# A change to a kernel

A Trainium2 kernel in raw Bass. Each change is traced through the code before it is run; then its result is given, and at the end why.

## The inputs

The reference program's inputs, by name, type and shape:

~~~text
x: float32 [4, 256, 256]
fside_BxSxS_0: float32 [4, 256, 256]
cond_512: float32 [4, 64]
L0_cond_w: float32 [256]
L0_cond_u: float32 [256]
L0_attn_W: float32 [256, 256]
L0_attn_g1: float32 [16]
L0_attn_g2: float32 [16]
L0_attn_g3: float32 [16]
L0_cond2_w: float32 [256]
L0_cond2_u: float32 [256]
L0_ffn_weight: bfloat16 [256, 256]
L0_ffn_bias: bfloat16 [256]
L1_cond_w: float32 [256]
L1_cond_u: float32 [256]
L1_attn_w_q: float32 [256, 256]
L1_attn_w_k: float32 [256, 256]
L1_attn_w_v: float32 [256, 256]
L1_attn_w_o: float32 [256, 256]
L1_cond2_w: float32 [256]
L1_cond2_u: float32 [256]
L1_ffn_w1: float32 [1024, 256]
L1_ffn_w2: float32 [256, 1024]
~~~

## The kernel

This version passes the check below. Parts that the changes do not touch are left out, as marked.

~~~python
from contextlib import ExitStack
import numpy as np
import concourse.bass as bass
from concourse import mybir
ALU = mybir.AluOpType
ACT = mybir.ActivationFunctionType
AX = mybir.AxisListType.X
F32 = mybir.dt.float32
BF16 = mybir.dt.bfloat16
FP8 = mybir.dt.float8e4
P = 128
B, T, C = 4, 256, 256
HALF = C // P
TT = T // P
SEG = HALF * T
N = B * SEG
H, D = 16, 16
SLOT = 32
CH = 4
PAIRS = H // 2
LAYERS = 4
HID = 4 * C
# ... lines 23 to 28 left out
QSCALE = float(D) ** -0.5
# ... lines 30 to 47 left out
def build(nc, xT_d, kT_d, vec_d, cond_d, gains_d, gcol_d, attn0_d, ffn0_d, bias0_d, attn1_d, w1_d, w2_d,
          ident_d, rope_d, out_d):
    ctx = ExitStack()
    with ctx:
        def sb(name, shape, dt=F32):
            return ctx.enter_context(nc.sbuf_tensor(name, shape, dt))
        S = {n: ctx.enter_context(nc.semaphore(n)) for n in LOADS + STEPS}
        xT = sb("xT", [P, N])
        kT = sb("kT", [P, N])
        sg = sb("sg", [P, N])
# ... lines 58 to 60 left out
        G = [sb(f"G{l}", [P, N]) for l in range(LAYERS)]
        EU = [sb(f"EU{i}", [P, N]) for i in range(2)]
        DT = [sb(f"DT{i}", [P, N + 8]) for i in range(2)]
        RING = 2
        mv = sb("mv", [P, RING, SEG])
# ... lines 66 to 68 left out
        db = sb("db", [P, RING, SEG])
        vec = sb("vec", [P, 2, LAYERS, HALF])
        cond = sb("cond", [P, B, 64])
# ... lines 72 to 78 left out
        ident = sb("ident", [P, P])
        identb = sb("identb", [P, P], BF16)
# ... lines 81 to 94 left out
        kp = sb("kp", [P, 2, 2 * TT * H, SLOT])
        TP = [sb(f"TP{i}", [P, CH, T]) for i in range(4)]
        E = sb("E", [P, 4, 2, 2 * T])
        vt = sb("vt", [P, 3, TT * H, 2 * D])
        rsum = sb("rsum", [P, 2, 4, TT])
        rrec = sb("rrec", [P, 4, 4, TT])
        ytmp = sb("ytmp", [P, TT, 4, D])
        yc = sb("yc", [P, 2, T])
        ytok = sb("ytok", [P, TT, C])
        yT = sb("yT", [P, HALF, T])
# ... lines 105 to 114 stand in the diff
        qTb = [bfv[:, 0], bfv[:, 1]]
        kTb = [bfv[:, 2], bfv[:, 3]]
        rot1 = [nf[:, i, :].rearrange("p (h d) -> p h d", d=D) for i in range(2)]
        rot2 = [nb[:, i, :].rearrange("p (h d) -> p h d", d=D) for i in range(2)]
        w1a = G[0][:, :].rearrange("p (h n c) -> p h n c", h=HALF, n=4)
        otile = G[1][:, 0:2 * C].rearrange("p (i c) -> p i c", i=2)
        xq8 = nf[:, 0, :].bitcast(FP8)
        y8 = mv[:, :, :].rearrange("p r c -> p (r c)").bitcast(BF16).rearrange("p (b c) -> p b c", b=B)
        w1f = ek[:, :]
# ... lines 124 to 134 stand in the diff
        hqT = [kT[:, HID + i * HID // 2:HID + (i + 1) * HID // 2].bitcast(BF16) for i in range(2)]
        PS = ctx.enter_context(nc.psum_tensor("PS", [P, 4, 512], F32))
        PM = ctx.enter_context(nc.psum_tensor("PM", [P, 2, 512], F32))
        PO = ctx.enter_context(nc.psum_tensor("PO", [P, 2, 512], F32))
        def seg(b, lo=0, n=SEG):
            return slice(b * SEG + lo, b * SEG + lo + n)
# ... lines 141 to 144 left out
        def wkv_slot(p):
            return {0: 0, 3: 1, 6: 2}.get(p % PAIRS, -1)
        def wkv_step(p):
            return B + 3 * (p // PAIRS) + wkv_slot(p)
        def vt_col(buf, row):
            return vt[:, buf, row, :]
# ... lines 151 to 158 stand in the diff
            for b in range(B):
                sp.dma_start(kT[:, seg(b)], kT_d[:, seg(b)]).then_inc(S[f"ld_k{b}"], 16)
                if b == 0:
                    sp.dma_start(cond[:], cond_d.partition_broadcast(P)).then_inc(S["ld_cond"], 16)
                    sp.dma_start(vec[:], vec_d).then_inc(S["ld_vec"], 16)
            for b in range(B):
                sp.dma_start(xT[:, seg(b)], xT_d[:, seg(b)]).then_inc(S[f"ld_x{b}"], 16)
            sp.dma_start(w0[:], attn0_d).then_inc(S["ld_attn0"], 16)
            sp.dma_start(ident[:], ident_d).then_inc(S["ld_ident"], 16)
# ... lines 168 to 171 left out
            sp.dma_start(rope[:], rope_d).then_inc(S["ld_rope"], 16)
            sp.wait_ge(S["a_done"], B)
# ... lines 174 to 178 left out
            for t in range(B * TT):
                sp.wait_ge(S["res_done"], t + 1)
                sp.dma_start(out_d[t * P:(t + 1) * P, :], otile[:, t % 2, :]).then_inc(S[f"stored{t % 2}"], 16)
# ... lines 182 to 184 left out
        def _(pool):
# ... lines 186 to 193 left out
            def wkv(n):
# ... lines 195 to 199 left out
                if n < B:
                    nc.gpsimd.tensor_tensor(mv[:, r], m, vf[:, seg(b)], ALU.mult).then_inc(S["mv_done"], 1)
# ... lines 202 to 206 left out
                if n >= B:
                    link(nc.gpsimd.tensor_tensor(nf[:, r], nf[:, r], nb[:, r], ALU.add))
                    nc.gpsimd.tensor_tensor(nf[:, r], nf[:, r], mv[:, r], ALU.add).then_inc(S["num_ready"], 1)
            def v_rows(b):
                pool.wait_ge(S["k0_done"], b + 1)
                if b >= 2:
                    pool.wait_ge(S["pv0_done"], CH * (b - 1))
                nc.gpsimd.tensor_tensor(vt[:, b % 2, :, 0:D], kp[:, b % 2, 0:TT * H, 0:D],
                                        gains[:, 2, None, :].broadcast_to([P, TT * H, D]),
                                        ALU.mult).then_inc(S["v0_done"], 1)
# ... lines 217 to 219 left out
            nc.gpsimd.tensor_scalar(fb[:], cth[:], 0.05, 0.45, ALU.mult, ALU.add).then_inc(S["decay_ready"], 1)
            link(nc.gpsimd.tensor_scalar(dtf[:], cth[:], 0.25, 0.75, ALU.mult, ALU.add))
            pool.wait_ge(S["decay_exp"], 2)
            for l in range(LAYERS):
                nc.gpsimd.tensor_tensor(dec[:, l], dw[:, l, None, :].broadcast_to([P, B, HALF]),
                                        dtf[:, :, None].broadcast_to([P, B, HALF]),
                                        ALU.mult).then_inc(S["decay_ready"], 1)
            decay_zero(0)
            nc.gpsimd.memset(kp[:, 0], 0.0).then_inc(S["pads_set"], 1)
# ... lines 229 to 232 left out
            nc.gpsimd.memset(kp[:, 1], 0.0).then_inc(S["pads_set"], 1)
# ... lines 234 to 249 left out
            pool.wait_ge(S["pv0_done"], B * CH)
# ... lines 251 to 276 left out
        def _(act):
            nc.scalar.preload_act_table_set("exp_and_others")
            def tanh(s, b):
                if s == 0:
                    act.wait_ge(S[f"ld_x{b}"], 16)
                else:
                    act.wait_ge(S["x_done"], B * (s - 1) + b + 1)
                if s == 1:
                    act.wait_ge(S["proj0_done"], b + 1)
                if s == 2:
                    act.wait_ge(S["xq8_done"], b + 1)
                if s == 3:
                    act.wait_ge(S["vproj_done"], b + 1)
                nc.scalar.activation(sg[:, seg(b)], xT[:, seg(b)], ACT.Tanh, scale=0.5).then_inc(S["tanh_done"], 1)
            def eu(l):
                if l >= 2:
                    act.wait_ge(S["den_ready"], B * (l - 1))
                for h in range(HALF):
                    nc.scalar.activation(halves(EU[l % 2])[:, :, h, :], halves(kT)[:, :, h, :], ACT.Exp,
                                         bias=vec[:, 1, l, h:h + 1]).then_inc(S["eu_done"], 1)
            def wkv(n):
                l, b, r = wkv_at(n)
                act.wait_ge(S["den_ready"], n + 1)
                nc.scalar.activation(df[:, r], df[:, r], ACT.Ln, bias=lnmin[:]).then_inc(S["ln_done"], 1)
                act.wait_ge(S["ln_done"], n + 1)
                nc.scalar.activation(df[:, r], df[:, r], ACT.Exp, scale=-1.0).then_inc(S["rec_done"], 1)
            def decay_wide(l):
# ... lines 304 to 306 left out
                nc.scalar.activation(DT[l % 2][:, 0:N].rearrange("p (s t) -> p s t", t=T),
                                     dec[:, l].rearrange("p b h -> p (b h)")[:, :, None]
                                     .broadcast_to([P, B * HALF, T]), ACT.Copy).then_inc(S["decay_wide"], 1)
            for b in range(B):
                act.wait_ge(S[f"ld_k{b}"], 16)
                nc.scalar.activation(ek[:, seg(b)], kT[:, seg(b)], ACT.Exp).then_inc(S["ek_raw"], 1)
                if b == 0:
                    act.wait_ge(S["ld_vec"], 16)
                    nc.scalar.activation(ew[:], vec[:, 0], ACT.Exp).then_inc(S["decay_exp"], 1)
                    act.wait_ge(S["decay_exp"], 1)
                    nc.scalar.activation(dw[:], ew[:], ACT.Exp, scale=-1.0).then_inc(S["decay_exp"], 1)
                    act.wait_ge(S["cond_sum"], 1)
                    nc.scalar.activation(cth[:], csum[:], ACT.Tanh, scale=0.5).then_inc(S["cond_tanh"], 1)
# ... lines 320 to 328 left out
            def rms(b):
# ... lines 330 to 333 left out
                nc.scalar.activation(sq, PM[:, 0, :], ACT.Square).then_inc(S["sq0_done"], 1)
# ... lines 335 to 338 left out
                nc.scalar.activation(rs[:], ss[:], ACT.Ln, scale=1.0 / D, bias=epsc[:]).then_inc(S["rs0_done"], 1)
                act.wait_ge(S["rs0_done"], 2 * b + 1)
                nc.scalar.activation(rs[:], rs[:], ACT.Exp, scale=-0.5).then_inc(S["rs0_done"], 1)
            def kT_copy(b):
                act.wait_ge(S["ktr0_done"], b + 1)
                if b >= 2:
                    act.wait_ge(S["qk0_done"], PAIRS * (b - 1))
                nc.scalar.activation(TP[b % 2][:], PM[:].rearrange("p k (c t) -> p (k c) t", t=T),
                                     ACT.Copy).then_inc(S["kT0_done"], 1)
            def yT_copy(b, turned, used, done):
# ... lines 349 to 351 left out
                nc.scalar.activation(yT[:], PM[:, 1, :].rearrange("p (h t) -> p h t", h=HALF),
                                     ACT.Copy).then_inc(S[done], 1)
            def rows_copy(q, ready, used, done):
# ... lines 355 to 357 left out
                nc.scalar.activation(yc[:, q % 2], PO[:, q % 2, 0:T], ACT.Copy).then_inc(S[done], 1)
# ... lines 359 to 363 left out
            for p in range(SLOTS0):
                b, j = divmod(p, PAIRS)
                if p < B * PAIRS:
# ... lines 367 to 369 left out
                    nc.scalar.activation(E[:, p % 4], PS[:, 2 * (p % 2):2 * (p % 2) + 2, :], ACT.Exp,
                                         bias=negc[:]).then_inc(S["e0_done"], 1)
# ... lines 372 to 390 left out
            for b in range(B):
                tanh(1, b)
            for b in range(B):
                act.wait_ge(S["ffn0_done"], b + 1)
                nc.scalar.activation(y8[:, b], PS[:, b, :], ACT.Copy, scale=sc8[:, 5:6]).then_inc(S["y8_done"], 1)
            def weight_round(n):
                act.wait_ge(S["wscale_done"], 1)
# ... lines 398 to 413 stand in the diff
                    bb = b + 2
                    if bb == 0:
                        act.wait_ge(S["pv0_done"], B * CH)
                    act.wait_ge(S["vproj_done"], bb + 1)
                    if bb >= 3:
# ... lines 419 to 425 stand in the diff
                    act.wait_ge(S["qtr_done"], bb + 1)
                    if bb >= 2:
                        act.wait_ge(S["mx_mm_done"], PAIRS * (bb - 1))
                    nc.scalar.activation(qTb[bb % 2], PM[:].rearrange("p k (c t) -> p (k c) t", t=T),
                                         ACT.Copy).then_inc(S["qTb_done"], 1)
                if j == 3 and b + 2 < B:
# ... lines 432 to 476 stand in the diff
            def link(ins):
                count[0] += 1
                ins.then_inc(S["dve_chain"], 1)
                dve.wait_ge(S["dve_chain"], count[0])
            def gate(n):
                l, b, r = wkv_at(n)
                if n < B:
                    link(nc.vector.tensor_tensor(nf[:, r], nf[:, r], nb[:, r], ALU.add))
                    dve.wait_ge(S["mv_done"], n + 1)
                    link(nc.vector.tensor_tensor(nf[:, r], nf[:, r], mv[:, r], ALU.add))
# ... lines 487 to 489 left out
                nc.vector.scalar_tensor_tensor(G[l][:, seg(b)], df[:, r], 1e8, nf[:, r], ALU.min, ALU.mult).then_inc(S["gate_ready"], 1)
            def wkv(n):
                l, b, r = wkv_at(n)
                m = EU[l % 2][:, seg(b)]
                if l == 0:
# ... lines 495 to 498 left out
                    nc.vector.tensor_tensor(ekv[:, seg(b)], ek[:, seg(b)], vf[:, seg(b)],
                                            ALU.mult).then_inc(S["ekv_done"], 1)
# ... lines 501 to 516 left out
            def gated(s, b):
                dve.wait_ge(S["tanh_done"], B * s + b + 1)
                dve.wait_ge(S["gate_ready"], B * s + b + 1)
                nc.vector.scalar_tensor_tensor(sg[:, seg(b)], sg[:, seg(b)], 1.0, G[s][:, seg(b)], ALU.add,
                                               ALU.mult).then_inc(S["a_done"], 1)
            def normed(b):
                dve.wait_ge(S["sq0_done"], b + 1)
                nc.vector.tensor_reduce(ss[:], sq.rearrange("p (h d) -> p h d", d=D), AX, ALU.add).then_inc(S["ss0_done"], 1)
# ... lines 525 to 529 left out
                nc.vector.tensor_tensor(kp[:, b % 2, 0:TT * H, 0:D], PM[:, 0, :].rearrange("p (h d) -> p h d", d=D),
                                        rs[:, :, None].broadcast_to([P, TT * H, D]),
                                        ALU.mult).then_inc(S["k0_done"], 1)
            def q_scaled(b):
                dve.wait_ge(S["kT0_done"], b + 1)
                if b >= 2:
                    dve.wait_ge(S["qk0_done"], PAIRS * (b - 1))
                nc.vector.tensor_scalar(TP[2 + b % 2][:], TP[b % 2][:], gq[:], None,
                                        ALU.mult).then_inc(S["qT0_done"], 1)
            def residual(done, n, s, b):
                dve.wait_ge(S[done], n)
                nc.vector.tensor_tensor(xT[:, seg(b)], PM[:, 1, :], xT[:, seg(b)], ALU.add).then_inc(S["x_done"], 1)
            dve.wait_ge(S["ld_cond"], 16)
            nc.vector.tensor_reduce(csum[:], cond[:], AX, ALU.add).then_inc(S["cond_sum"], 1)
# ... lines 544 to 549 left out
            nc.vector.tensor_scalar(negc[:], gmax[:], -(D ** 0.5), None, ALU.mult).then_inc(S["gains_done"], 1)
# ... lines 551 to 562 left out
            def v_over_sums(q):
# ... lines 564 to 568 left out
                rows = vt[:, b % 2].rearrange("p (v h) e -> p v h e", v=TT)[:, :, 4 * c:4 * c + 4, :]
                nc.vector.tensor_tensor(rows[:, :, :, D:2 * D], rows[:, :, :, 0:D],
                                        rrec[:, q % 4].rearrange("p g v -> p v g")[:, :, :, None]
                                        .broadcast_to([P, TT, 4, D]), ALU.mult).then_inc(S["vcols_done"], 1)
            def group_out(q):
                b, c = divmod(q, CH)
                rows = PO[:, q % 2, T:2 * T].rearrange("p (u g e) -> p u g e", u=TT, g=4)
# ... lines 576 to 583 left out
                nc.vector.tensor_tensor(ytok[:, :, c * 64:(c + 1) * 64].rearrange("p u (g d) -> p u g d", g=4),
                                        rows[:, :, :, D:2 * D], ytmp[:], ALU.add).then_inc(S["y0_done"], 1)
# ... lines 586 to 611 left out
            for b in range(B):
                gated(1, b)
                dve.wait_ge(S["a_done"], B + b + 1)
                link(nc.vector.tensor_reduce(pm[:, b:b + 1], sg[:, seg(b)], AX, ALU.max, apply_absolute_value=True))
            nc.vector.tensor_reduce(sc8[:, 1:2], pm[:], AX, ALU.max).then_inc(S["xmax_done"], 1)
# ... lines 617 to 623 left out
            for b in range(B):
                nc.vector.tensor_scalar(xq8[:, seg(b)], sg[:, seg(b)], sc8[:, 7:8], None,
                                        ALU.mult, saturate=False).then_inc(S["xq8_done"], 1)
            for b in range(B):
# ... lines 628 to 631 left out
                nc.vector.tensor_tensor(xT[:, seg(b)], xT[:, seg(b)], y8[:, b], ALU.add).then_inc(S["x_done"], 1)
            def rotary(b, u):
                ps = PM[:, u, :].rearrange("p (h d) -> p h d", d=D)
                dve.wait_ge(S["qkproj_done"], TT * b + u + 1)
                if b >= 1:
                    dve.wait_ge(S["qkp_done"], 2 * (TT * (b - 1) + u + 1))
                rows, hd = 2 * H, D // 2
                link(nc.vector.tensor_tensor(rot1[u], ps, rope[:, u, 0, None, :].broadcast_to([P, rows, D]), ALU.mult))
                link(nc.vector.tensor_tensor(rot2[u][:, :, 0:hd], ps[:, :, hd:D],
                                             rope[:, u, 1, None, 0:hd].broadcast_to([P, rows, hd]), ALU.mult))
                nc.vector.tensor_tensor(rot2[u][:, :, hd:D], ps[:, :, 0:hd],
                                        rope[:, u, 1, None, hd:D].broadcast_to([P, rows, hd]),
                                        ALU.mult).then_inc(S["rope_done"], 1)
            def negmax(n):
                b, j = divmod(n, PAIRS)
                dve.wait_ge(S["mx_mm_done"], n + 1)
# ... lines 648 to 654 stand in the diff
                rows = PO[:, q % 2, T:2 * T].rearrange("p (u g e) -> p u g e", u=TT, g=4)
                dve.wait_ge(S["turned1_done"], q + 1)
                link(nc.vector.reciprocal(rrec[:, q % 4].rearrange("p g u -> p u g"), rows[:, :, :, D]))
                if b >= 1 and c == 0:
                    dve.wait_ge(S["ytr1_done"], b)
                nc.vector.tensor_tensor(ytok[:, :, c * 64:(c + 1) * 64].rearrange("p u (g d) -> p u g d", g=4),
                                        rows[:, :, :, 0:D],
                                        rrec[:, q % 4].rearrange("p g u -> p u g")[:, :, :, None]
                                        .broadcast_to([P, TT, 4, D]), ALU.mult).then_inc(S["y1_done"], 1)
            def weight_abs():
                dve.wait_ge(S["ld_w1"], 16)
                link(nc.vector.tensor_reduce(wsc[:, 0:1], w1f, AX, ALU.add, apply_absolute_value=True))
                dve.wait_ge(S["ld_w2"], 16)
                nc.vector.tensor_reduce(wsc[:, 1:2], w2f, AX, ALU.add,
                                        apply_absolute_value=True).then_inc(S["wabs_done"], 1)
            def weight_scale():
                dve.wait_ge(S["wsum_done"], 1)
                link(nc.vector.tensor_scalar(wsc[:, 2:4], PO[:, 1, 0:2], 1.0 / (HID * C), EPS_BIT, ALU.mult,
                                             ALU.max))
                nc.vector.reciprocal(wsc[:, 4:6], wsc[:, 2:4]).then_inc(S["wscale_done"], 1)
            def weight_ternary(n):
                w, q = ((w1f, w1q), (w2f, w2q))[n]
# ... lines 677 to 705 stand in the diff
                link(nc.vector.tensor_scalar(f[:, 1], f[:, 0], EPS_BIT, None, ALU.max))
                link(nc.vector.reciprocal(f[:, 2], f[:, 1]))
                link(nc.vector.tensor_scalar(f[:, 3], f[:, 2], 127.0, None, ALU.mult))
                for u in range(TT):
                    link(nc.vector.tensor_scalar(xrnd[b % 2][:, u], a[:, u], f[:, 3, u:u + 1], ROUND, ALU.mult,
                                                 ALU.add))
                nc.vector.tensor_scalar(xqb[b % 2], xrnd[b % 2], -ROUND, 127.0, ALU.add,
                                        ALU.min).then_inc(S["xqb_done"], 1)
                link(nc.vector.tensor_scalar(f[:, 4], f[:, 1], wsc[:, 2:3], 1.0 / 127.0, ALU.mult, ALU.mult))
# ... lines 715 to 727 stand in the diff
                nc.vector.tensor_scalar(hrelu[t % 2], PS[:, 2 * (t % 2):2 * (t % 2) + 2, :], 0.0, None, ALU.max,
# ... lines 729 to 735 stand in the diff
                link(nc.vector.reciprocal(f[:, 9], f[:, 8]))
                link(nc.vector.tensor_scalar(f[:, 10], f[:, 9], f[:, 5], 127.0, ALU.mult, ALU.mult))
                link(nc.vector.tensor_scalar(f[:, 11], f[:, 8], wsc[:, 3:4], 1.0 / 127.0, ALU.mult, ALU.mult))
            def hidden_q(t):
                b, u = divmod(t, TT)
# ... lines 741 to 747 stand in the diff
                dve.wait_ge(S["ffn1_done"], t + 1)
# ... lines 749 to 776 stand in the diff
                pe.wait_ge(S["a_done"], b + 1)
                if b == 0:
                    pe.wait_ge(S["ld_attn0"], 16)
                else:
                    pe.wait_ge(S["kT0_done"], b)
                for u in range(TT):
                    for k in range(HALF):
                        ins = nc.tensor.matmul(PM[:, 0, u * C:(u + 1) * C], sg[:, seg(b, k * T + u * P, P)],
                                               w0[:, 0, k, :], start=(k == 0), stop=(k == HALF - 1))
                ins.then_inc(S["proj0_done"], 1)
            def turn(b, first, done, wait):
                for s, n in wait:
                    pe.wait_ge(S[s], n)
                for c in range(CH):
                    for u in range(TT):
                        src = kp[:, b % 2, first + u * H + 4 * c:first + u * H + 4 * c + 4, :]
                        at = (c % 2) * T + u * P
# ... lines 794 to 874 left out
            def project_qk(b):
                pe.wait_ge(S["a_done"], 2 * B + b + 1)
# ... lines 877 to 880 left out
                if b >= 2:
                    pe.wait_ge(S["qT1_done"], b - 1)
# ... lines 883 to 888 left out
            def project_v(b):
                pe.wait_ge(S["rope_done"], TT * b + 1)
                for u in range(TT):
                    for k in range(HALF):
                        ins = nc.tensor.matmul(PM[:, 0, u * C:(u + 1) * C], sg[:, seg(b, k * T + u * P, P)],
                                               w1a[:, k, 2, :], start=(k == 0), stop=(k == HALF - 1))
                ins.then_inc(S["vproj_done"], 1)
            MASKED, SHIFTED = D + 2, D + 1
            def maxima(n):
                b, j = divmod(n, PAIRS)
                c = j // 2
                if j == 0:
                    pe.wait_ge(S["kTb_done"], b + 1)
# ... lines 902 to 914 stand in the diff
                b, j = divmod(p, PAIRS)
                c = j // 2
                if j == 0:
# ... lines 918 to 935 stand in the diff
                if q >= 2:
                    pe.wait_ge(S["y1_done"], q - 1)
                if q == 3:
                    pe.wait_ge(S["wscale_done"], 1)
                for v, q0, col in ((0, 0, 0), (1, P, 2 * P)):
                    for g in range(4):
                        ins = nc.tensor.matmul(PO[SLOT * g:SLOT * (g + 1), q % 2, q0:T], vt[:, b % 3, v * H + 4 * c + g, :],
# ... lines 943 to 948 stand in the diff
                    scores1(p)
                if 0 <= p + LEAD < B * PAIRS:
                    maxima(p + LEAD)
                if p == 9:
                    pe.wait_ge(S["wabs_done"], 1)
                    pe.wait_ge(S["pads_set"], 4)
                    pe.wait_ge(S["y1_done"], 2)
                    nc.tensor.matmul(PO[:, 1, 0:2], ones[:], wsc[:, 0:2], start=True, stop=True)\
                        .then_inc(S["wsum_done"], 1)
                if p % 2 == 1 and 0 <= (p - 5) // 2 < B * CH:
                    turn_rows((p - 5) // 2, "rows1_done", "turned1_done")
                if p % 2 == 1 and 0 <= (p - 3) // 2 < B * CH:
                    values1((p - 3) // 2)
                if j == 0 and b + 2 < B:
                    project_qk(b + 2)
                if j == 1 and b + 2 < B:
                    project_v(b + 2)
                if j == 2 and b + 2 < B:
# ... lines 967 to 1039 stand in the diff
    return a.reshape(k, P, -1).transpose(1, 0, 2)
def _rope_tables():
    t = np.arange(T, dtype=np.float32)
    inv = (np.float32(1.0) / np.float32(10000.0) ** (np.arange(0, D, 2, dtype=np.float32) / np.float32(D)))
    f = np.outer(t, inv.astype(np.float32)).astype(np.float32)
    cos, sin = np.cos(f), np.sin(f)
    both = np.stack([np.concatenate([cos, cos], 1), np.concatenate([-sin, sin], 1)], 1)
# ... lines 1047 to 1081 left out
~~~

## The check

Each version is built for the chip and then run in the instruction-level simulator with its race detector on. The run must end, and the outputs must be finite and agree with the reference within bounds. A version can fail by a data race, a semaphore race, a deadlock, NaN or inf, wrong values, a read of memory that it has not written, or a refusal by the build. The simulator fills memory that was never written with NaN and refuses most reads of bytes that still belong to an earlier tile.

## Change 1, to the kernel above

~~~diff
--- before.py
+++ after.py
@@ -105,10 +105,10 @@
         sq = kp[:, 0, TT * H:TT * H + TT * H // 2, :].rearrange("p a b -> p (a b)")
         ss = sb("ss", [P, TT * H])
         rs = sb("rs", [P, TT * H])
-        pm = cond[:, 1, 0:B]
-        sc8 = cond[:, 1, 8:16]
-        wsc = cond[:, 1, 16:24]
-        fs = cond[:, 0, :].rearrange("p (a b c) -> p a b c", a=2, b=16)
+        pm = cond[:, 2, 0:B]
+        sc8 = cond[:, 2, 8:16]
+        wsc = cond[:, 2, 16:24]
+        fs = cond[:, 0:2, :].rearrange("p n (a b c) -> p (n a) b c", a=2, b=16)
         qT1 = [TP[3], DT[0][:, 0:CH * T].rearrange("p (c t) -> p c t", c=CH)]
         kT1 = [TP[0], TP[1], TP[2]]
         bfv = DT[1][:, 0:2 * CH * T].bitcast(BF16).rearrange("p (n c t) -> p n c t", n=4, c=CH)
@@ -124,11 +124,11 @@
         w2f = ekv[:, :]
         w1q = vf[:, 0:N // 2].bitcast(BF16)
         w2q = vf[:, N // 2:N].bitcast(BF16)
-        x3tok = [mv[:, i, :].rearrange("p (u c) -> p u c", u=TT) for i in range(2)]
+        x3tok = [G[2][:, i * SEG:(i + 1) * SEG].rearrange("p (u c) -> p u c", u=TT) for i in range(B)]
         xrnd = [df[:, i, :].rearrange("p (u c) -> p u c", u=TT) for i in range(2)]
-        xqb = [db[:, i, 0:SEG // 2].bitcast(BF16).rearrange("p (u c) -> p u c", u=TT) for i in range(2)]
-        xqT = [db[:, i, SEG // 2:SEG].bitcast(BF16).rearrange("p (u k t) -> p u k t", u=TT, k=HALF)
-               for i in range(2)]
+        xqb = [mv[:, i, 0:SEG // 2].bitcast(BF16).rearrange("p (u c) -> p u c", u=TT) for i in range(2)]
+        xqT = [db[:, i // 2, (i % 2) * SEG // 2:(i % 2 + 1) * SEG // 2].bitcast(BF16)
+               .rearrange("p (u k t) -> p u k t", u=TT, k=HALF) for i in range(B)]
         hrelu = [EU[0][:, i * HID:(i + 1) * HID] for i in range(2)]
         hsq = [EU[1][:, i * HID:(i + 1) * HID] for i in range(2)]
         hqb = [kT[:, i * HID // 2:(i + 1) * HID // 2].bitcast(BF16) for i in range(2)]
@@ -151,8 +151,14 @@
         def head_rows(c, g):
             return 4 * c + g
         SLOTS0 = B * PAIRS + 8
-        SLOTS1 = range(-2 * PAIRS, B * PAIRS + 8)
+        TILES = B * TT
+        FFN1_SLOT = [B * PAIRS + 2 + t + (6 if t >= TILES - TT else 0) for t in range(TILES)]
+        SLOTS1 = range(-2 * PAIRS, FFN1_SLOT[-1] + 7)
         LEAD = 10
+        def max_bank(n):
+            return 2 if n >= LEAD or n % 2 == 0 else 0
+        def ffn1_tiles(p, lag):
+            return [t for t in range(TILES) if FFN1_SLOT[t] + lag == p]
         block = ctx.enter_context(nc.Block())
         @block.sync
         def _(sp):
@@ -398,16 +404,40 @@
                 w = (w1f, w2f)[n]
                 nc.scalar.activation(w, w, ACT.Copy, scale=wsc[:, 4 + n:5 + n],
                                      bias=ROUND).then_inc(S["wround_done"], 1)
+            def hqT_copy(t):
+                act.wait_ge(S["hqtr_done"], t + 1)
+                if t >= 2:
+                    act.wait_ge(S["ffn1_done"], t - 1)
+                nc.scalar.activation(hqT[t % 2], PO[:, 0, :].bitcast(BF16), ACT.Copy,
+                                     bias=-128.0).then_inc(S["hqT_done"], 1)
+            def square(t):
+                act.wait_ge(S["relu_done"], t + 1)
+                if t >= 2:
+                    act.wait_ge(S["hq_done"], t - 1)
+                nc.scalar.activation(hsq[t % 2], hrelu[t % 2], ACT.Square).then_inc(S["sqr_done"], 1)
+            def x3_copy(b):
+                act.wait_ge(S["tok_done"], b + 1)
+                nc.scalar.activation(x3tok[b], PM[:, 1, :].rearrange("p (u c) -> p u c", u=TT),
+                                     ACT.Copy).then_inc(S["x3_done"], 1)
             for p in SLOTS1:
                 b, j = p // PAIRS, p % PAIRS
+                for t in ffn1_tiles(p, 4):
+                    hqT_copy(t)
                 if j == 0 and b + 2 < B:
                     tanh(2, b + 2)
+                if j == 0 and 2 <= b <= B + 1:
+                    tanh(3, b - 2)
+                if j == 3 and 2 <= b <= B + 1:
+                    x3_copy(b - 2)
+                for t in ffn1_tiles(p, 1):
+                    square(t)
                 if 0 <= p < B * PAIRS:
-                    act.wait_ge(S["s1_done"], p + 1)
                     if p >= 4:
                         act.wait_ge(S["pv1_done"], (p - 4) // 2 + 1)
-                    nc.scalar.activation(E[:, p % 4, :, 0:384], PS[:, 0:2, 0:384], ACT.Exp,
-                                         scale=QSCALE).then_inc(S["e1_done"], 1)
+                    for i in range(2):
+                        act.wait_ge(S["s1_done"], 2 * p + i + 1)
+                        nc.scalar.activation(E[:, p % 4, i, 0:384], PS[:, i, 0:384], ACT.Exp,
+                                             scale=QSCALE).then_inc(S["e1_done"], 1)
                 if p % 2 == 0 and 0 <= p // 2 - 2 < B * CH:
                     rows_copy(p // 2 - 2, "pv1_done", "turned1_done", "rows1_done")
                 if j == 1 and b + 2 < B:
@@ -419,7 +449,7 @@
                         act.wait_ge(S["pv1_done"], CH * (bb - 2))
                     nc.scalar.activation(vt[:, bb % 3, :, 0:D], PM[:, 0, :].rearrange("p (h d) -> p h d", d=D),
                                          ACT.Copy).then_inc(S["v1_done"], 1)
-                if j == 6 and b >= 1:
+                if j == 6 and 1 <= b <= B:
                     yT_copy(b - 1, "ytr1_done", "out1_done", "yT1_done")
                 if j == 2 and b + 2 < B:
                     bb = b + 2
@@ -432,45 +462,18 @@
                     bb = b + 2
                     act.wait_ge(S["ktr_done"], bb + 1)
                     if bb >= 3:
-                        act.wait_ge(S["s1_done"], PAIRS * (bb - 2))
+                        act.wait_ge(S["s1_done"], 2 * PAIRS * (bb - 2))
                     nc.scalar.activation(kT1[bb % 3][:], PM[:].rearrange("p k (c t) -> p (k c) t", t=T),
                                          ACT.Copy).then_inc(S["kT1_done"], 1)
                 if j == 7 and 0 <= b + 1 < B:
                     bb = b + 1
                     act.wait_ge(S["qre_done"], bb + 1)
                     if bb >= 2:
-                        act.wait_ge(S["s1_done"], PAIRS * (bb - 1))
+                        act.wait_ge(S["s1_done"], 2 * PAIRS * (bb - 1))
                     nc.scalar.activation(qT1[bb % 2][:, :, :], PM[:].rearrange("p k (c t) -> p (k c) t", t=T),
                                          ACT.Copy).then_inc(S["qT1_done"], 1)
                 if p in (12, 20):
                     weight_round((p - 12) // 8)
-            def hqT_copy(t):
-                act.wait_ge(S["hqtr_done"], t + 1)
-                if t >= 2:
-                    act.wait_ge(S["ffn1_done"], t - 1)
-                nc.scalar.activation(hqT[t % 2], PO[:, 0, :].bitcast(BF16), ACT.Copy,
-                                     bias=-128.0).then_inc(S["hqT_done"], 1)
-            def square(t):
-                act.wait_ge(S["relu_done"], t + 1)
-                if t >= 2:
-                    act.wait_ge(S["hq_done"], t - 1)
-                nc.scalar.activation(hsq[t % 2], hrelu[t % 2], ACT.Square).then_inc(S["sqr_done"], 1)
-            for i in range(B + 1):
-                t = TT * (i - 1)
-                if i < B:
-                    tanh(3, i)
-                if i >= 1:
-                    square(t)
-                if i < B:
-                    act.wait_ge(S["tok_done"], i + 1)
-                    if i >= 2:
-                        act.wait_ge(S["res_done"], TT * (i - 1))
-                    nc.scalar.activation(x3tok[i % 2], PM[:, 1, :].rearrange("p (u c) -> p u c", u=TT),
-                                         ACT.Copy).then_inc(S["x3_done"], 1)
-                if i >= 1:
-                    square(t + 1)
-                    hqT_copy(t)
-                    hqT_copy(t + 1)
         @block.vector
         def _(dve):
             count = [0]
@@ -648,7 +651,8 @@
                 if j == 0:
                     dve.wait_ge(S["qtr_done"], b + 1)
                 for u, (lo, hi) in enumerate(((0, P), (P, 3 * P))):
-                    nc.vector.tensor_reduce(kp[:, b % 2, u * H + 2 * j:u * H + 2 * j + 2, D], PS[:, 2:4, lo:hi], AX,
+                    at0 = max_bank(n)
+                    nc.vector.tensor_reduce(kp[:, b % 2, u * H + 2 * j:u * H + 2 * j + 2, D], PS[:, at0:at0 + 2, lo:hi], AX,
                                             ALU.max, negate=True).then_inc(S["negmax_done"], 1)
             def heads_out(q):
                 b, c = divmod(q, CH)
@@ -677,29 +681,10 @@
                 dve.wait_ge(S["wround_done"], n + 1)
                 link(nc.vector.tensor_scalar(q, w, -ROUND, 1.0, ALU.add, ALU.min))
                 nc.vector.tensor_scalar(q, q, -1.0, None, ALU.max).then_inc(S["wq_done"], 1)
-            for p in SLOTS1:
-                b, j = p // PAIRS, p % PAIRS
-                if j == 0 and b + 2 < B:
-                    gated(2, b + 2)
-                if j == 0 and b + 2 < B:
-                    if b == -2:
-                        dve.wait_ge(S["ld_rope"], 16)
-                    for u in range(TT):
-                        rotary(b + 2, u)
-                if p == 9:
-                    weight_scale()
-                if 0 <= p + LEAD < B * PAIRS:
-                    negmax(p + LEAD)
-                if p % 2 == 0 and 0 <= p // 2 - 3 < B * CH:
-                    heads_out(p // 2 - 3)
-                if j == 7 and b >= 1:
-                    residual("out1_done", b, 2, b - 1)
-                if p == 8:
-                    weight_abs()
-                if p in (14, 22):
-                    weight_ternary((p - 14) // 8)
             def quantise(b):
-                f = fs[:, b % 2]
+                f = fs[:, b]
+                if b >= 2:
+                    dve.wait_ge(S["xqtr_done"], b - 1)
                 dve.wait_ge(S["tok_done"], b + 1)
                 a = PM[:, 0, :].rearrange("p (u c) -> p u c", u=TT)
                 link(nc.vector.tensor_reduce(f[:, 0], a, AX, ALU.max, apply_absolute_value=True))
@@ -715,13 +700,11 @@
                 link(nc.vector.tensor_tensor(f[:, 5], f[:, 4], f[:, 4], ALU.mult))
             def xqT_copy(b):
                 dve.wait_ge(S["xqtr_done"], b + 1)
-                if b >= 2:
-                    dve.wait_ge(S["hid_done"], TT * (b - 1))
-                nc.vector.tensor_copy(xqT[b % 2].rearrange("p u k t -> p (u k t)"),
+                nc.vector.tensor_copy(xqT[b].rearrange("p u k t -> p (u k t)"),
                                       PM[:, 0, 0:SEG // 2].bitcast(BF16)).then_inc(S["xqT_done"], 1)
             def relu(t):
                 b, u = divmod(t, TT)
-                f = fs[:, b % 2]
+                f = fs[:, b]
                 dve.wait_ge(S["hid_done"], t + 1)
                 if t >= 2:
                     dve.wait_ge(S["sqr_done"], t - 1)
@@ -729,7 +712,7 @@
                                         ALU.max, accum_out=f[:, 6, u:u + 1]).then_inc(S["relu_done"], 1)
             def row_scales(t):
                 b, u = divmod(t, TT)
-                f = fs[:, b % 2, :, u:u + 1]
+                f = fs[:, b, :, u:u + 1]
                 dve.wait_ge(S["relu_done"], t + 1)
                 link(nc.vector.tensor_tensor(f[:, 7], f[:, 6], f[:, 6], ALU.mult))
                 link(nc.vector.tensor_scalar(f[:, 8], f[:, 7], f[:, 5], EPS_BIT, ALU.mult, ALU.max))
@@ -741,7 +724,7 @@
                 dve.wait_ge(S["sqr_done"], t + 1)
                 if t >= 2:
                     dve.wait_ge(S["hqtr_done"], t - 1)
-                nc.vector.tensor_scalar(hqb[t % 2], hsq[t % 2], fs[:, b % 2, 10, u:u + 1], 128.0, ALU.mult,
+                nc.vector.tensor_scalar(hqb[t % 2], hsq[t % 2], fs[:, b, 10, u:u + 1], 128.0, ALU.mult,
                                         ALU.add).then_inc(S["hq_done"], 1)
             def final(t):
                 b, u = divmod(t, TT)
@@ -749,28 +732,42 @@
                 dve.wait_ge(S["x3_done"], b + 1)
                 if t >= 2:
                     dve.wait_ge(S[f"stored{t % 2}"], 16 * (t // 2))
-                nc.vector.scalar_tensor_tensor(otile[:, t % 2], PO[:, 1, u * C:(u + 1) * C], fs[:, b % 2, 11, u:u + 1], x3tok[b % 2][:, u],
+                nc.vector.scalar_tensor_tensor(otile[:, t % 2], PO[:, 1, u * C:(u + 1) * C], fs[:, b, 11, u:u + 1], x3tok[b][:, u],
                                                ALU.mult, ALU.add).then_inc(S["res_done"], 1)
-            for i in range(B + 1):
-                t = TT * (i - 1)
-                if i >= 1:
+            for p in SLOTS1:
+                b, j = p // PAIRS, p % PAIRS
+                for t in ffn1_tiles(p, 6):
+                    final(t)
+                if j == 1 and 2 <= b <= B + 1:
+                    gated(3, b - 2)
+                if j == 3 and 2 <= b <= B + 1:
+                    quantise(b - 2)
+                if j == 5 and 2 <= b <= B + 1:
+                    xqT_copy(b - 2)
+                for t in ffn1_tiles(p, 1):
                     relu(t)
                     row_scales(t)
-                if i < B:
-                    gated(3, i)
-                if i >= 1:
-                    relu(t + 1)
-                    row_scales(t + 1)
+                for t in ffn1_tiles(p, 2):
                     hidden_q(t)
-                if i < B:
-                    quantise(i)
-                if i >= 1:
-                    hidden_q(t + 1)
-                if i < B:
-                    xqT_copy(i)
-                if i >= 1:
-                    final(t)
-                    final(t + 1)
+                if j == 0 and b + 2 < B:
+                    gated(2, b + 2)
+                if j == 0 and b + 2 < B:
+                    if b == -2:
+                        dve.wait_ge(S["ld_rope"], 16)
+                    for u in range(TT):
+                        rotary(b + 2, u)
+                if p == 9:
+                    weight_scale()
+                if 0 <= p + LEAD < B * PAIRS:
+                    negmax(p + LEAD)
+                if p % 2 == 0 and 0 <= p // 2 - 3 < B * CH:
+                    heads_out(p // 2 - 3)
+                if j == 7 and 1 <= b <= B:
+                    residual("out1_done", b, 2, b - 1)
+                if p == 8:
+                    weight_abs()
+                if p in (14, 22):
+                    weight_ternary((p - 14) // 8)
         @block.tensor
         def _(pe):
             def project0(b):
@@ -902,13 +899,14 @@
                     pe.wait_ge(S["qTb_done"], b + 1)
                 if n == 0:
                     pe.wait_ge(S["y8_done"], B)
-                else:
-                    pe.wait_ge(S["negmax_done"], 2 * n)
+                elif n >= 2:
+                    pe.wait_ge(S["negmax_done"], 2 * (n if n > LEAD else n - 1))
+                at0 = max_bank(n)
                 q, k = qTb[b % 2], kTb[b % 2]
                 for i in range(2):
                     r = SLOT * (2 * (j % 2) + i)
                     for at, u, v, rows in ((0, 0, 0, MASKED), (P, 1, 0, D), (2 * P, 1, 1, MASKED)):
-                        ins = nc.tensor.matmul(PS[:, 2 + i, at:at + P], q[r:r + rows, c, u * P:(u + 1) * P],
+                        ins = nc.tensor.matmul(PS[:, at0 + i, at:at + P], q[r:r + rows, c, u * P:(u + 1) * P],
                                                k[r:r + rows, c, v * P:(v + 1) * P], start=True, stop=True)
                 ins.then_inc(S["mx_mm_done"], 1)
             def scores1(p):
@@ -918,18 +916,20 @@
                     pe.wait_ge(S["qT1_done"], b + 1)
                 if p == 0:
                     pe.wait_ge(S["y8_done"], B)
-                if p >= 1:
-                    pe.wait_ge(S["e1_done"], p)
+                if p == 0:
+                    pe.wait_ge(S["negmax_done"], 2 * LEAD)
                 q, k = qT1[b % 2], kT1[b % 3]
-                for at, v, u, rows in ((0, 0, 0, MASKED), (P, 0, 1, SHIFTED), (2 * P, 1, 1, MASKED)):
-                    for i in range(2):
-                        r = SLOT * (2 * (j % 2) + i)
+                for i in range(2):
+                    if p >= 1:
+                        pe.wait_ge(S["e1_done"], 2 * (p - 1) + i + 1)
+                    r = SLOT * (2 * (j % 2) + i)
+                    for at, v, u, rows in ((0, 0, 0, MASKED), (P, 0, 1, SHIFTED), (2 * P, 1, 1, MASKED)):
                         ins = nc.tensor.matmul(PS[:, i, at:at + P], k[r:r + rows, c, v * P:(v + 1) * P],
                                                q[r:r + rows, c, u * P:(u + 1) * P], start=True, stop=True)
-                ins.then_inc(S["s1_done"], 1)
+                    ins.then_inc(S["s1_done"], 1)
             def values1(q):
                 b, c = divmod(q, CH)
-                pe.wait_ge(S["e1_done"], 2 * q + 2)
+                pe.wait_ge(S["e1_done"], 4 * q + 4)
                 if c == 0:
                     pe.wait_ge(S["v1_done"], b + 1)
                     pe.wait_ge(S["v_ones"], 1)
@@ -943,6 +943,62 @@
                                                E[:, (2 * q + g // 2) % 4, g % 2, col:col + T - q0],
                                                start=(v == 0), stop=(v == TT - 1))
                 ins.then_inc(S["pv1_done"], 1)
+            def token_rows(b):
+                pe.wait_ge(S["a_done"], 3 * B + b + 1)
+                pe.wait_ge(S["x_done"], 2 * B + b + 1)
+                pe.wait_ge(S["qT1_done"], min(b + 3, B))
+                if b >= 1:
+                    pe.wait_ge(S["xqT_done"], b)
+                    pe.wait_ge(S["x3_done"], b)
+                for n, tile in enumerate((sg, xT)):
+                    for u in range(TT):
+                        for k in range(HALF):
+                            at = u * C + k * P
+                            ins = nc.tensor.transpose(PM[:, n, at:at + P], tile[:, seg(b, k * T + u * P, P)], ident[:])
+                ins.then_inc(S["tok_done"], 1)
+            def turn_x(b):
+                pe.wait_ge(S["xqb_done"], b + 1)
+                for u in range(TT):
+                    for k in range(HALF):
+                        at = (u * HALF + k) * P
+                        ins = nc.tensor.transpose(PM[:, 0, 0:SEG // 2].bitcast(BF16)[:, at:at + P],
+                                                  xqb[b % 2][:, u, k * P:(k + 1) * P], identb[:])
+                ins.then_inc(S["xqtr_done"], 1)
+            def hidden(t):
+                b, u = divmod(t, TT)
+                pe.wait_ge(S["xqT_done"], b + 1)
+                pe.wait_ge(S["wq_done"], 2)
+                if t == 0:
+                    pe.wait_ge(S["e1_done"], 2 * B * PAIRS)
+                if t == 1:
+                    pe.wait_ge(S["negmax_done"], 2 * B * PAIRS)
+                if t >= 2:
+                    pe.wait_ge(S["relu_done"], t - 1)
+                for n in range(2):
+                    for k in range(HALF):
+                        ins = nc.tensor.matmul(PS[:, 2 * (t % 2) + n, :], xqT[b][:, u, k, :],
+                                               w1q[:, k * HID + n * 512:k * HID + (n + 1) * 512],
+                                               start=(k == 0), stop=(k == HALF - 1))
+                ins.then_inc(S["hid_done"], 1)
+            def turn_hidden(t):
+                pe.wait_ge(S["hq_done"], t + 1)
+                if t == 0:
+                    pe.wait_ge(S["y1_done"], B * CH)
+                if t >= 1:
+                    pe.wait_ge(S["hqT_done"], t)
+                for k in range(HID // P):
+                    ins = nc.tensor.transpose(PO[:, 0, :].bitcast(BF16)[:, k * P:(k + 1) * P],
+                                              hqb[t % 2][:, k * P:(k + 1) * P], identb[:])
+                ins.then_inc(S["hqtr_done"], 1)
+            def down(t):
+                u = t % TT
+                pe.wait_ge(S["hqT_done"], t + 1)
+                if t >= 1:
+                    pe.wait_ge(S["res_done"], t)
+                for k in range(HID // P):
+                    ins = nc.tensor.matmul(PO[:, 1, u * C:(u + 1) * C], hqT[t % 2][:, k * P:(k + 1) * P], w2q[:, k * C:(k + 1) * C],
+                                           start=(k == 0), stop=(k == HID // P - 1))
+                ins.then_inc(S["ffn1_done"], 1)
             for p in SLOTS1:
                 b, j = p // PAIRS, p % PAIRS
                 if 0 <= p < B * PAIRS:
@@ -967,73 +1023,24 @@
                     turn(b + 2, 0, "qtr_done", [("qkp_done", 2 * TT * (b + 3)), ("v1_done", b + 3)])
                 if j == 3 and b + 2 < B:
                     turn(b + 2, TT * H, "ktr_done", [("qTb_done", b + 3)])
-                if j == 5 and b >= 1:
+                if j == 2 and 2 <= b <= B + 1:
+                    token_rows(b - 2)
+                if j == 4 and 2 <= b <= B + 1:
+                    turn_x(b - 2)
+                if j == 5 and 1 <= b <= B:
                     turn_y(b - 1, "ytr1_done", [("y1_done", CH * b), ("kT1_done", min(b + 3, B)),
-                                                ("qT1_done", min(b + 1, B))])
-                if j == 6 and b >= 1:
+                                                ("qT1_done", min(b + 1, B))] + ([("x3_done", b - 1)] if b >= 2 else []))
+                if j == 6 and 1 <= b <= B:
                     project_out(w1a[:, :, 3, :], "yT1_done", b, "out1_done")
                 if j == 7 and 0 <= b + 1 < B:
                     turn(b + 1, 0, "qre_done", [("negmax_done", 2 * PAIRS * (b + 2)), ("kT1_done", min(b + 3, B))]
-                         + ([("x_done", 2 * B + b)] if b >= 1 else []))
-            def token_rows(b):
-                pe.wait_ge(S["a_done"], 3 * B + b + 1)
-                pe.wait_ge(S["x_done"], 3 * B if b == 0 else 3 * B)
-                if b >= 1:
-                    pe.wait_ge(S["xqT_done"], b)
-                    pe.wait_ge(S["x3_done"], b)
-                for n, tile in enumerate((sg, xT)):
-                    for u in range(TT):
-                        for k in range(HALF):
-                            at = u * C + k * P
-                            ins = nc.tensor.transpose(PM[:, n, at:at + P], tile[:, seg(b, k * T + u * P, P)], ident[:])
-                ins.then_inc(S["tok_done"], 1)
-            def turn_x(b):
-                pe.wait_ge(S["xqb_done"], b + 1)
-                for u in range(TT):
-                    for k in range(HALF):
-                        at = (u * HALF + k) * P
-                        ins = nc.tensor.transpose(PM[:, 0, 0:SEG // 2].bitcast(BF16)[:, at:at + P],
-                                                  xqb[b % 2][:, u, k * P:(k + 1) * P], identb[:])
-                ins.then_inc(S["xqtr_done"], 1)
-            def hidden(t):
-                b, u = divmod(t, TT)
-                pe.wait_ge(S["xqT_done"], b + 1)
-                pe.wait_ge(S["wq_done"], 2)
-                if t >= 2:
-                    pe.wait_ge(S["relu_done"], t - 1)
-                for n in range(2):
-                    for k in range(HALF):
-                        ins = nc.tensor.matmul(PS[:, 2 * (t % 2) + n, :], xqT[b % 2][:, u, k, :],
-                                               w1q[:, k * HID + n * 512:k * HID + (n + 1) * 512],
-                                               start=(k == 0), stop=(k == HALF - 1))
-                ins.then_inc(S["hid_done"], 1)
-            def turn_hidden(t):
-                pe.wait_ge(S["hq_done"], t + 1)
-                if t >= 1:
-                    pe.wait_ge(S["hqT_done"], t)
-                for k in range(HID // P):
-                    ins = nc.tensor.transpose(PO[:, 0, :].bitcast(BF16)[:, k * P:(k + 1) * P],
-                                              hqb[t % 2][:, k * P:(k + 1) * P], identb[:])
-                ins.then_inc(S["hqtr_done"], 1)
-            def down(t):
-                u = t % TT
-                pe.wait_ge(S["hqT_done"], t + 1)
-                if t >= 1:
-                    pe.wait_ge(S["res_done"], t)
-                for k in range(HID // P):
-                    ins = nc.tensor.matmul(PO[:, 1, u * C:(u + 1) * C], hqT[t % 2][:, k * P:(k + 1) * P], w2q[:, k * C:(k + 1) * C],
-                                           start=(k == 0), stop=(k == HID // P - 1))
-                ins.then_inc(S["ffn1_done"], 1)
-            for i in range(B + 1):
-                if i < B:
-                    token_rows(i)
-                    turn_x(i)
-                    for u in range(TT):
-                        hidden(TT * i + u)
-                if i >= 1:
-                    for u in range(TT):
-                        turn_hidden(TT * (i - 1) + u)
-                        down(TT * (i - 1) + u)
+                         + ([("x_done", 2 * B + b)] if b >= 1 else []) + ([("xqT_done", b - 1)] if b >= 2 else []))
+                for t in ffn1_tiles(p, 0):
+                    hidden(t)
+                for t in ffn1_tiles(p, 3):
+                    turn_hidden(t)
+                for t in ffn1_tiles(p, 5):
+                    down(t)
 def _channel_major(a):
     return np.ascontiguousarray(a.transpose(2, 0, 1).reshape(HALF, P, B, T).transpose(1, 2, 0, 3)).reshape(P, N)
 def _by_rows(a, k):
~~~

### Trace

1. Hunks in order.
- Scratch: `pm`, `sc8`, `wsc` move to `cond[:, 2]`; `fs` spans `cond[:, 0:2]`, four rows of [16, 2].
- Aliases: `x3tok` moves to `G[2]` (B copies), `xqb` to `mv`, `xqT` to four quarters of `db`.
- Schedule: `FFN1_SLOT`, longer `SLOTS1`, `max_bank`, `ffn1_tiles`.
- ACT: `hqT_copy`, `square`, `x3_copy`, `tanh(3)` enter the slot loop; Exp split per bank, `e1_done` doubled.
- ACT: `yT_copy` bounded by b <= B; `s1_done` waits doubled; tail loop removed.
- DVE: `negmax` reads `max_bank`; `quantise` gains an `xqtr_done` wait; `xqT_copy` loses `hid_done`; `fs[:, b]`; loops merged.
- PE: `maxima` banks and waits; `scores1` per bank; `values1` wait; FFN functions enter the loop with new waits.

2. Numbers. PAIRS = 8, TILES = 8, FFN1_SLOT = 34..39, 46, 47; SLOTS1 runs p = -16..53, b up to 6. For batch bb = 0..3: tanh(3) at p = 16, 24, 32, 40; gated one slot later; token_rows at 18, 26, 34, 42; quantise and x3_copy at 19..43; turn_x at 20..44; xqT_copy at 21..45.

3. Scratch. `fs` needs 4 × 32 floats = 128 = `cond[:, 0:2]`; the merge (n a) has n step 64, a step 32, contiguous. `wsc`, `sc8` in row 2 are disjoint from it. The `csum` reduce reads `cond` early in the DVE stream, with many `link` waits before the new writes. No overlap arises.

4. Are the new aliases free? `G[2]` segment b is read by `gated(2, b)` at p = -16, -8, 0, 8. `x3_copy(0)` waits `tok_done` 1, and token_rows(0) waits `a_done` 3B+1 = 13, which follows all four gated(2) increments. `mv` holds `y8`, read by the x_done adds numbered 5..8; token_rows waits `x_done` 9+b and quantise waits `tok_done`. `xqb[b % 2]` reuse waits `xqtr_done` b-1. `db` is last used in the wkv steps 3·(p//8)+slot, in attention 0; `gated(3, 0)` waits `gate_ready` 13; the last reads of `db` are in left-out lines. Each `xqT[b]` is written once, so the dropped `hid_done` wait guards nothing.

5. `maxima` banks. n = 0..9 use banks 2,0,2,0,...; n = 9 is bank 0; n ≥ 10 bank 2. `negmax(n)` adds 2, finishing at 2n+2. For 2 ≤ n ≤ 10 the wait is 2(n-1) = completion of negmax(n-2), the previous user of the same banks: n = 2 waits 2, n = 10 waits 18 (negmax(8), bank 2). n = 11 waits 22 = negmax(10). n = 1 writes banks 0,1 after the `y8_done` B wait of n = 0 on the PE queue. `scores1(0)` writes banks 0,1 after `negmax_done` 20, negmax(9) complete; negmax(9) is issued by DVE at p = -1. All pairs are ordered.

6. Scores. `s1_done` reaches 2p+i+1 after bank i of slot p; ACT waits that. PE rewrites bank i after `e1_done` 2(p-1)+i+1, the Exp of that bank. `values1(q)` needs slots 2q, 2q+1: 4q+4. `kT1`, `qT1` waits 2·8·(bb-2), 2·8·(bb-1) scale correctly. The three matmuls into bank i share row start r, one row tile per bank.

7. PM bank 0 and 1 sequence per b. token_rows(bb) at b = bb+2, j = 2 follows `turn(qre)` for batch b at slot 8b-1, read by the qT1 copy giving `qT1_done` b+1 = bb+3: the wait `min(b + 3, B)` matches (3, 4, 4, 4). Bank 1 was read by `residual` of batch bb at slot 8(bb+1)+7, giving `x_done` 9+bb, waited. The yT read of bank 1 precedes project_out, which precedes that residual. turn_x waits `xqb_done`, after the linked reads of bank 0 in quantise. At j = 3 quantise reads bank 0 and x3_copy bank 1: different banks.

8. `turn_y` at j = 5. `yT_copy` reads `PM[:, 1]`, so turn_y writes bank 1; it waits `x3_done` b-1, the copy of batch b-2 from j = 3. xqT_copy reads bank 0 meanwhile. `turn(qre)` at j = 7 writes both banks: waits `xqT_done` b-1 and `x_done` 2B+b. For b = 2: xqT 1, x_done 10. project_qk runs only for b ≤ 1, before any token_rows. The bodies of turn_y and project_out are left out.

9. `sg` and `xT`. `tanh(3, bb)` waits `x_done` 9+bb (DVE slot 8bb+15) and `vproj_done`. tanh(2) ends at p = 8, tanh(3) starts at 16, so `tanh_done` 13+bb and `a_done` 13+bb keep their meaning. Segments are distinct per batch.

10. `hidden(t)` banks. t = 0 writes banks 0,1 after `e1_done` 64; t = 1 writes 2,3 after `negmax_done` 64; the last maxima (p = 21) precede negmax. t ≥ 2 waits `relu_done` t-1. `wq_done` 2 comes at p = 22. xqT for t = 4,5 comes at slot 37, for t = 6,7 at slot 45, ahead of hidden at 38 and 46.

11. PO. values1(15) runs at p = 33, rows_copy(15) at 34, turn_rows(15) at 35, heads_out(15) at 36. `turn_hidden(0)` at 37 waits `y1_done` 16, which covers both banks, since heads_out waits `turned1_done` and turn_rows waits `rows1_done`. `down(0)` at 39 follows on the PE queue. `down(t)` waits `res_done` t, so final(t-1) has left bank 1.

12. SBUF aliases of the FFN. `hrelu`, `hsq` sit in EU, `hqb`, `hqT` in `kT`, `otile` in `G[1]`. `qT1` uses DT[0], `bfv` DT[1], `w1a` `G[0]`; none coincide. EU and `kT` feed the wkv of layer 3; `gated(3, b)` waits `gate_ready` 13+b, and relu(0) at slot 35 follows only gated(3, 2). The wkv steps reach 4+9+2 = 15 inside attention 0, earlier in the DVE and ACT streams; the exact lines are left out. `xrnd` in `df` is reused under links on DVE.

13. Deadlock in steady state. Slot p: PE does hidden(t), turn_hidden(t-3), down(t-5); ACT hqT_copy(t-4), square(t-1); DVE final(t-6), relu(t-1), hidden_q(t-2). turn_hidden(t-3) needs `hq_done` from DVE slot p-1 and `hqT_done` t-3, hqT_copy(t-4) from ACT slot p, which needs turn_hidden(t-4) (slot p-1) and down(t-6) (slot p-1). down(t-5) needs `res_done` t-5, final(t-6) at DVE slot p, which needs down(t-6). square(t-1) needs relu at DVE slot p, after final. relu(t-1) needs `sqr_done` from two slots before. No cycle closes.

14. Mixed slots. p = 38: ACT runs hqT_copy(0), square(3), yT_copy(3); PE project_out waits yT; turn_y at 37 precedes turn_hidden(0). square(3) needs relu(3), needing hidden(3) at PE 37. p = 42: token_rows(3) needs gated(3, 3) at DVE 41, after final(1), needing down(1) at 40; tanh(3, 3) at ACT 40 needs residual at DVE 39, needing project_out at 38. p = 43: x3_copy(3) follows hqT_copy(5). Last: hidden(7) 47, down(7) 52, final(7) 53, inside the range. final(6) needs `x3_done` 4 from 43. Every wait points backward or acyclically within a slot.

15. Weighing. No fault certain from the printed lines was found. The riskiest new access is token_rows writing both PM banks amid attention, closed by `qT1_done` `min(b + 3, B)` and `x_done` `2 * B + b + 1`. Residual risk lies in left-out users of EU, `db` and PM. The forecast is a pass.

Verdict before the run: it passes the check (chance of passing: 72 in 100).

### Result

The version passed the check.

## Why change 1 passed

A near version failed with a data race:

~~~text
PsumBankConflict: PSUM bank conflict (core 0): PE WRITE(PO) and the earlier DVE READ(PO) both use PSUM bank 7, partitions 0-31, and nothing orders them: the earlier instruction is DVE instruction #473 and engine PE is only synchronized with DVE instructions through #471.
[cut]
~~~

From that version to this one:

~~~diff
--- before.py
+++ after.py
@@ -433,5 +433,4 @@
                     square(t)
                 if 0 <= p < B * PAIRS:
-                    act.wait_ge(S["s1_done"], p + 1)
                     if p >= 4:
                         act.wait_ge(S["pv1_done"], (p - 4) // 2 + 1)
@@ -995,6 +994,6 @@
                 u = t % TT
                 pe.wait_ge(S["hqT_done"], t + 1)
-                if t >= 2:
-                    pe.wait_ge(S["res_done"], t - 1)
+                if t >= 1:
+                    pe.wait_ge(S["res_done"], t)
                 for k in range(HID // P):
                     ins = nc.tensor.matmul(PO[:, 1, u * C:(u + 1) * C], hqT[t % 2][:, k * P:(k + 1) * P], w2q[:, k * C:(k + 1) * C],
~~~

The tightest place is PO bank 1 in the FFN tail. `down(t)` writes `PO[:, 1, u * C:(u + 1) * C]` and `final(t)` reads the same half on DVE. With u = t % 2, consecutive tiles use different halves, but C = 256 floats twice fills one 2 KiB bank. The Trainium skill, "PSUM — Partial Sum Buffer", states the deciding rule: two engines in one bank and quadrant collide even at different addresses.

The new schedule puts `final(t-1)` (lag 6) and `down(t)` (lag 5) in the same slot for every t from 1 on except t = 6, for t = 1 slot 40. The line that orders them is `pe.wait_ge(S["res_done"], t)`: `final(t-1)` raises `res_done` to t.

The near version waited `res_done` t - 1, and only for t >= 2. That covers `final(t-2)`, the reader of the same half, and leaves `final(t-1)` unordered. The message fits: PE WRITE(PO) against DVE READ(PO) in bank 7, the last bank, which is `PO[:, 1]` if PS, PM and PO take 4, 2 and 2 banks in order. It names no function, but the only other difference is one extra ACT wait on `s1_done` in the near version, which cannot open a race, so the pair is a `down` and the `final` before it. The gap from #471 to #473 fits `down(1)` and `final(0)`: PE last waited on `hidden_q(3)` through `hq_done` 4, and DVE then runs `residual` and `final(0)`. That is the first exposed trip, because `down(1)` had no `res_done` wait. Neither version was run on the chip.

The trace in hindsight. Step 11 decided it: "`down(t)` waits `res_done` t, so final(t-1) has left bank 1", the very wait the near version weakened. Step 4 gives the wkv steps as "3·(p//8)+slot" and drops the leading `B` of `wkv_step`; step 12 counts it, and nothing rests on the slip. Step 4 (`db`), step 8 (`turn_y`, `project_out`) and step 12 (EU, `kT`) rested on left-out lines; step 12's "inside attention 0" was inferred from `wkv_step`, whose callers are not printed. Step 11's "turn_rows waits `rows1_done`" was read from the call's arguments, the body being left out. The pass settles these doubts for the simulator only.

To carry over. When a raw Bass schedule puts a matmul into one half of a PSUM bank in the same slot as a DVE read of the other half, check that the PE waits for the latest reader of the whole bank, not only of its own columns.
